# A change to a kernel

A Trainium2 kernel in raw Bass. Each change is traced through the code before it is run; then its result is given, and at the end why.

## The inputs

From the reference program:

~~~python
kernel_name = 'mk_gnn_ffn_d2_gnn_r16_1f936d'
~~~

The reference program's inputs, by name, type and shape:

~~~text
x: float32 [625, 512]
src: int32 [20000]
dst: int32 [20000]
L0_gnn_W_conv: float32 [512, 128]
L0_gnn_b_conv: float32 [128]
L0_gnn_W_lin: float32 [128, 512]
L0_gnn_b_lin: float32 [512]
L0_ffn_Wa: float32 [3, 160, 160]
L0_ffn_ba: float32 [3, 160]
L0_ffn_Ws: float32 [3, 160, 160]
L0_ffn_bs: float32 [3, 160]
L1_gnn_W: float32 [3, 512, 512]
L1_gnn_b: float32 [3, 512]
L1_ffn_Wr: float32 [15, 512]
L1_ffn_br: float32 [15]
L1_ffn_W1: float32 [16, 512, 2048]
L1_ffn_b1: float32 [16, 2048]
L1_ffn_W2: float32 [16, 2048, 512]
L1_ffn_b2: float32 [16, 512]
~~~

## The kernel

This version passes the check below. Parts that the changes do not touch are left out, as marked.

~~~python
from contextlib import ExitStack
import numpy as np
import concourse.bass as bass
from concourse import mybir
F32 = mybir.dt.float32
BF16 = mybir.dt.bfloat16
F16 = mybir.dt.float16
I32 = mybir.dt.int32
U32 = mybir.dt.uint32
ALU = mybir.AluOpType
ACT = mybir.ActivationFunctionType
AX = mybir.AxisListType
N_NODES, DIM, N_EDGES = 625, 512, 20000
NCH = 5
NC = N_NODES // NCH
KD = DIM // 128
HALF = (N_NODES + 1) // 2
NPAD = 2 * HALF
HALVES = ((0, HALF), (HALF, N_NODES))
EPS = 1e-5
RING = 4
GROUP = RING * NC
EG = N_EDGES // GROUP
LAST = NC + 2
SW = NPAD + 2
DW = NC + 1
ACT_D = 2
GE = 160
GM, GT = 128, GE - 128
CASES = 4
NT = CASES + 1
NF = 5
RESULT = 100
NE, HID = 16, 2048
MH = HID // 128
SA, SB_ = 64, 32
ROWS = SA + SB_
FIXED = 2
MORE = (N_NODES - 1) // SA
MAX_PAIRS = NE // 2 + -(-MORE // 2)
TAB = 2 * MAX_PAIRS
ZROWS = 5 * NCH * ROWS
assert (TAB + 1) * SA + NE * SB_ + SA <= ZROWS
ROUND = 12582912.0
FREE_BANKS = ((0, 1), (2, 5), (3, 4), (6, 7))
def build(nc, x, src, dst, Wconv, bconv, Wlin, blin, Wa, ba, Ws, bs, Wg, bg, Wr, br, W1, b1, W2, b2, out):
    ctx = ExitStack()
    with ctx:
        ctx.enter_context(nc.allow_non_contiguous_dma(reason="small bias columns"))
        def sb(name, shape, dt=F32):
            return ctx.enter_context(nc.sbuf_tensor(name, shape, dt))
        def sem(name):
            return ctx.enter_context(nc.semaphore(name))
# ... lines 54 to 56 left out
        xn = sb("xn", [128, NCH, DIM])
        XT = sb("XT", [128, 4 * NPAD])
        H = sb("H", [128, NCH * DIM])
        FB = sb("FB", [128, 4 * NPAD])
        C = sb("C", [128, NCH, NPAD])
        G = sb("G", [128, KD * DIM])
        ident = sb("ident", [128, 128])
# ... lines 64 to 69 left out
        iota = sb("iota", [128, NPAD], F16)
# ... lines 71 to 81 left out
        w3_T = sb("w3_T", [128, NT, 2 * CASES])
        feat = sb("feat", [128, NCH, NF, 2])
        small = sb("small", [128, 760])
        gidx = sb("gidx", [128, NCH], U32)
        ranges = sb("ranges", [1, 3, NCH], I32)
        npairs_t = sb("npairs_t", [1, 1], I32)
        home = small[:, 728:744]
        thr = small[:, 640:656]
        tab = small[0:1, 656:656 + 2 * (TAB + 2)].bitcast(I32).rearrange("p (a t) -> p a t", a=2)
        P = ctx.enter_context(nc.psum_tensor("P", [128, 8, 512], F32))
        sqd = H[:, 1512:1512 + ACT_D * DW // 2].bitcast(BF16).rearrange("p (r n) -> p r n", r=ACT_D)
        S = H[:, 0:RING * SW // 2].bitcast(BF16).rearrange("p (r n) -> p r n", r=RING)
        D = H[:, RING * SW // 2:RING * (SW + DW) // 2].bitcast(BF16).rearrange("p (r n) -> p r n", r=RING)
# ... lines 95 to 116 left out
        def ffn_features(layer, t):
            if t < CASES:
                return (FB if layer else XT)[:, t * N_NODES:(t + 1) * N_NODES]
            return H[:, layer * N_NODES:(layer + 1) * N_NODES]
        def ffn_group(g):
            layer, h, t = g // (2 * NT), g // NT % 2, g % NT
            return (layer, t) + HALVES[h]
# ... lines 124 to 129 left out
        xTB = H[:, 2048:2048 + KD * SB_].rearrange("p (k s) -> p k s", k=KD)
        hT = FB[:, 0:MH * SA].rearrange("p (m s) -> p m s", m=MH)
        hTB = FB[:, MH * SA:MH * ROWS].rearrange("p (m s) -> p m s", m=MH)
        xr = [XT[0:SA, b * DIM:(b + 1) * DIM] for b in range(2)]
        xrB = FB[0:SB_, MH * ROWS:MH * ROWS + DIM]
        y_sb = XT[:, 1024:1280]
        y_sbB = XT[:, 1280:1280 + DIM]
        sel = XT[:, 1792:1792 + NCH * SA].rearrange("p (c s) -> p c s", c=NCH)
        b1_nat = G[0:4 * NE, 0:DIM]
        b1T = G[:, 512:768]
        bT = [G[:, 768 + b * MH:768 + (b + 1) * MH] for b in range(2)]
        b2_sb = G[0:NE, 1024:1024 + DIM]
        bsel = G[0:NE, 1536:1536 + SA]
        maps = C[:, :, :].rearrange("p c n -> p (c n)")
        key_row, slot_of, slot_ofB = (maps[:, i * NPAD:i * NPAD + N_NODES] for i in range(3))
        part, part64, part32, part_t = (small[:, 756 + i:757 + i] for i in range(4))
        x_dram = nc.dram_tensor("x_rows", [ZROWS, DIM], F32, kind="Internal").ap()
        def sv(at, *dims):
            n = int(np.prod(dims))
            v = small[:, at:at + n]
            names = " ".join(f"d{i}" for i in range(len(dims)))
            if len(dims) > 1:
                v = v.rearrange(f"p ({names}) -> p {names}", **{f"d{i}": d for i, d in enumerate(dims)})
            return v
        leaf = sv(150, NCH, NE)
        keys = sv(716, NCH)
        oh16 = small[:, 230:230 + NCH * NE // 2].bitcast(BF16).rearrange("p (c e) -> p c e", e=NE)
        s_edges, s_x, s_wconv, s_blin, s_cols = (sem(n) for n in ("edges_in", "x_in", "wconv_in", "blin_in", "cols_in"))
        s_wlin, s_ffnw, s_win, s_gw, s_bg2 = (sem(n) for n in ("wlin_in", "ffnw_in", "win_in", "gnnw_in", "bg2_in"))
        s_w1 = [sem(f"w1_in{b}") for b in range(2)]
        s_w2 = [[sem(f"w2_in{b}_{q}") for q in range(4)] for b in range(2)]
        s_xr = [sem(f"tile_rows_in{b}") for b in range(2)]
        s_iota, s_ident, s_rev, s_ones, s_loops, s_winz = (sem(n) for n in
            ("iota_ready", "ident_ready", "rev_ready", "ones_ready", "loops_ready", "win_cleared"))
        s_pool = sem("pool_chain")
        s_zero, s_yz = sem("zeros_ready"), sem("zeros_stored")
        s_dve = sem("dve_chain")
        s_var, s_std, s_ln = sem("var_ready"), sem("std_ready"), sem("layernorm_ready")
        s_tp, s_tpc = sem("transposed"), sem("transposed_copied")
# ... lines 169 to 176 left out
        s_feat, s_fT, s_fTc, s_wmid, s_wmidc = (sem(n) for n in ("feat_ready", "featT", "featT_copied", "wmid_T", "wmid_copied"))
        s_fm, s_fd, s_fa, s_y3 = sem("ffn_mm"), sem("ffn_dve_copied"), sem("ffn_act_copied"), sem("ffn_out_ready")
        s_fTz = sem("inputs_cleared")
        s_keys, s_sel = sem("row_keys_ready"), sem("tile0_selector_ready")
        s_y3c, s_wint = sem("ffn_out_copied"), sem("win_tail_copied")
        s_xsum = sem("x1_plus_norm")
        s_gh, s_ghc, s_ga, s_gac, s_x3 = (sem(n) for n in ("gnn_h", "gnn_h_copied", "gnn_agg", "gnn_agg_copied", "x3_ready"))
        s_lg, s_oh, s_rank, s_table = (sem(n) for n in ("logits", "onehot16", "ranks", "table_ready"))
        s_wrz, s_fold, s_lgT, s_lgc = (sem(n) for n in ("router_cleared", "fold_ready", "logits_by_feature", "logits_copied"))
        s_scat, s_b2, s_b1, s_b1T, s_b1Tc = (sem(n) for n in
            ("rows_scattered", "b2_in", "b1_in", "b1_transposed", "b1_copied"))
        s_krow, s_slot, s_bsel, s_comb, s_add = (sem(n) for n in
            ("key_rows", "slot_map_ready", "bias_selector_ready", "rows_combined", "rows_added"))
        s_xT, s_xTc = sem("tile_transposed"), sem("tile_copied")
        s_h, s_hc, s_hT, s_gelu, s_l2 = (sem(n) for n in ("hidden_bank", "hidden_copied", "hidden_transposed", "gelu_done", "expert_out"))
        s_bTc, s_ycp, s_w1u = sem("tile_bias_copied"), sem("y_copied"), sem("w1_rows_used")
        s_xrB, s_xTB, s_xTBc, s_hB, s_hBc, s_hTB, s_geluB, s_l2B = (sem(n) for n in ("more_rows_in", "more_transposed",
            "more_copied", "more_hidden", "more_hidden_copied", "more_hidden_transposed", "more_gelu", "more_out"))
        s_fin, s_out = sem("final_ready"), sem("out_stored")
        block = ctx.enter_context(nc.Block())
        ALL_CHUNKS = ((0, NCH),)
        LAST_CHUNKS = ((0, 3), (3, 4), (4, 5))
        def rows16(n):
            return ((0, n // 16 * 16), (n // 16 * 16, n))
        n_zero, n_ffnw = [0], [0]
        @block.sync
        def _(sp):
            for i, e in enumerate((src, dst)):
                sp.dma_start(ei[:, i, :], e.rearrange("(g e) -> g e", e=GROUP)).then_inc(s_edges, 16)
            xv = x.rearrange("(c p) d -> p c d", p=NC)
            for a, b in rows16(NC):
                sp.dma_start(xs[a:b, :, :], xv[a:b]).then_inc(s_x, 16)
            sp.dma_start(wconv, Wconv.rearrange("(k p) n -> p k n", p=128)).then_inc(s_wconv, 16)
            sp.wait_ge(s_zero, 1)
            blk = ROWS * NCH
            for at in range(0, ZROWS, blk):
                sp.dma_start(x_dram[at:at + blk, :].rearrange("(p c) n -> p c n", p=ROWS), xn[0:ROWS, :, :]).then_inc(s_yz, 16)
                n_zero[0] += 16
            sp.dma_start(bconv_c[:, :], bconv.rearrange("(p a) -> p a", a=1)).then_inc(s_cols, 16)
            for l in range(2):
                sp.dma_start(bg_c[:, l, :], bg[l, :].rearrange("(k p) -> p k", p=128)).then_inc(s_cols, 16)
            sp.dma_start(br_b[0:NC, :], br.rearrange("(a n) -> a n", a=1).to_broadcast([NC, 15])).then_inc(s_cols, 16)
            for q, (w, b) in enumerate(((Wa, ba), (Ws, bs))):
                loads = [(wnat[:, q, :], w[1, 0:GM, 0:GM]),
# ... lines 221 to 256 left out
            for l in range(3):
# ... lines 258 to 260 left out
                if l == 0:
                    sp.dma_start(bg2_b[0:NC, :], bg[2:3, :].to_broadcast([NC, DIM])).then_inc(s_bg2, 16)
            sp.wait_ge(s_gh, NCH * 3)
            sp.dma_start(b1_nat, b1.rearrange("e (q n) -> (e q) n", q=4)).then_inc(s_b1, 16)
            sp.dma_start(b2_sb, b2).then_inc(s_b2, 16)
            def load_rows(b, i):
                at = sp.value_load(tab[0:1, 1, bass.ds(i, 1)], min_val=0, max_val=ZROWS - SA)
                sp.dma_start(xr[b], x_dram[bass.ds(at, SA), :]).then_inc(s_xr[b], 16)
            sp.wait_ge(s_table, 1)
            sp.wait_ge(s_scat, 16 * NCH)
            load_rows(1, 1)
            load_rows(0, 2)
            last = sp.value_load(npairs_t[0:1, 0:1], min_val=NE // 2 - 1, max_val=MAX_PAIRS - 1)
            at = sp.value_load(tab[0:1, 1, bass.ds(2 * last, 1)], min_val=0, max_val=ZROWS - ROWS)
            sp.dma_start(xrB, x_dram[bass.ds(at + SA, SB_), :]).then_inc(s_xrB, 16)
            with sp.Fori(0, last) as p:
                for b in range(2):
                    done = 2 * p + b + 1
                    e = sp.value_load(tab[0:1, 0, bass.ds(done + 1, 1)], min_val=0, max_val=NE - 1)
                    for k in range(KD):
                        if k < KD - 1:
                            sp.wait_ge(s_w1u, (done - 1) * (KD - 1) + k + 1)
                        else:
                            sp.wait_ge(s_h, done * 2)
                        sp.dma_start(w1_sb[b][:, k, :], W1[bass.ds(e, 1), k * 128:(k + 1) * 128, :].rearrange("a p n -> (a p) n")).then_inc(s_w1[b], 16)
                    sp.wait_ge(s_xT, done + 1)
                    load_rows(1 - b, done + 2)
                    for q in range(4):
                        sp.wait_ge(s_l2, 4 * (done - 1) + q + 1)
                        sp.dma_start(w2_sb[b][:, 4 * q:4 * q + 4, :],
                                     W2[bass.ds(e, 1), q * DIM:(q + 1) * DIM, :].rearrange("a (p m) n -> p (a m) n", p=128)).then_inc(s_w2[b][q], 16)
            for c in range(NCH):
                sp.wait_ge(s_fin, c + 1)
# ... lines 294 to 297 left out
        def _(pool):
            n = [0]
            def link(ins):
                n[0] += 1
                ins.then_inc(s_pool, 1)
                pool.wait_ge(s_pool, n[0])
            nc.gpsimd.iota(iota_i[:, :], pattern=[[1, NPAD]], base=0, channel_multiplier=0).then_inc(s_iota, 1)
            nc.gpsimd.iota(part_i, pattern=[[0, 1]], base=0, channel_multiplier=1)
            nc.gpsimd.iota(rev_i, pattern=[[0, NCH * 4], [-1, 16]], base=16, channel_multiplier=0).then_inc(s_rev, 1)
            nc.gpsimd.memset(wnat[:, 4, :], 0.0)
            nc.gpsimd.memset(w3_T[:, :, :], 0.0)
            nc.gpsimd.memset(wr_T[:, :, :], 0.0).then_inc(s_wrz, 1)
            nc.gpsimd.memset(xn[:, :, :], 0.0).then_inc(s_zero, 1)
            link(nc.gpsimd.memset(ident[:, :], 0.0))
            nc.gpsimd.affine_select(out=ident[:, :], in_=ident[:, :], compare_op=ALU.not_equal, fill=1.0, base=0,
                                    pattern=[[-1, 128]], channel_multiplier=1).then_inc(s_ident, 1)
            nc.gpsimd.memset(ones[:, :], 1.0).then_inc(s_ones, 1)
            link(nc.gpsimd.memset(ones16[:, :], 1.0))
            nc.gpsimd.affine_select(out=tri16[:, :], in_=ones16[:, :], compare_op=ALU.is_gt, fill=0.0, base=0,
                                    pattern=[[1, 128]], channel_multiplier=-1).then_inc(s_ones, 1)
            nc.gpsimd.memset(S[:, :, NPAD:SW], 1.0).then_inc(s_ones, 1)
            link(nc.gpsimd.memset(loops[:, :], 0.0))
            nc.gpsimd.affine_select(out=ident16, in_=ident16, compare_op=ALU.not_equal, fill=1.0, base=0,
                                    pattern=[[-1, NC]], channel_multiplier=1).then_inc(s_loops, 1)
            nc.gpsimd.memset(G[:, 1024:1024 + 4 * GE], 0.0).then_inc(s_winz, 1)
            pool.wait_ge(s_blk, NCH)
            nc.gpsimd.memset(fT, 0.0).then_inc(s_fTz, 1)
            pool.wait_ge(s_fTc, 1)
            nc.gpsimd.tensor_tensor(xs[0:NC, :, :], xs[0:NC, :, :], xn[0:NC, :, :], ALU.add).then_inc(s_xsum, 1)
            pool.wait_ge(s_keys, 1)
            for c in range(NCH):
                nc.gpsimd.indirect_dma_start(out=x_dram[:, :], out_offset=bass.IndirectOffsetOnAxis(ap=gidx[0:NC, c:c + 1], axis=0),
                                             in_=xn[0:NC, c, :], in_offset=None).then_inc(s_scat, 16)
        @block.scalar
        def _(act):
            batch_no = [0]
            def sqrt_var(batches=ALL_CHUNKS):
                for first, end in batches:
                    batch_no[0] += 1
                    act.wait_ge(s_var, batch_no[0])
                    nc.scalar.activation(rstd[0:NC, first:end], rstd[0:NC, first:end], ACT.Sqrt).then_inc(s_std, 1)
            tp_no = [0]
            def copy_chunk(c, bank):
                tp_no[0] += 1
                act.wait_ge(s_tp, tp_no[0])
                nc.scalar.activation(XTn[:, :, c * NC:(c + 1) * NC], P[:, bank, 0:KD * NC].rearrange("p (k n) -> p k n", k=KD),
                                     ACT.Copy).then_inc(s_tpc, 1)
            def copy_transposed(bank=0):
                for c in range(NCH):
                    copy_chunk(c, bank + c)
# ... lines 348 to 368 left out
            def into_c(t):
                b0, cols = 2 * (t % 3), slice(t * NC, (t + 1) * NC)
                act.wait_ge(s_turned, t + 1)
                nc.scalar.activation(C[0:NC, 0:4, cols], P[0:NC, b0, 0:4 * NC].rearrange("p (m n) -> p m n", m=4), ACT.Copy)
                nc.scalar.activation(C[0:NC, 4, cols], P[0:NC, b0 + 1, 0:NC], ACT.Copy).then_inc(s_A, 1)
# ... lines 374 to 462 left out
        def _(pe):
            def keep_warm(n, data, bank=7):
                for _ in range(n):
                    nc.tensor.matmul(P[:, bank, 0:DIM], ident[0:NC, :], data, start=True, stop=True)
# ... lines 467 to 502 left out
            def turn_block(t):
                pe.wait_ge(s_ct, t + 1)
                for m in range(NCH):
                    tr = nc.tensor.transpose(P[0:NC, 2 * (t % 3) + m // 4, (m % 4) * NC:(m % 4 + 1) * NC],
                                             ct[t % 2][:, m * NC:(m + 1) * NC], ident[0:NC, 0:NC])
                tr.then_inc(s_turned, 1)
            def transpose_chunk(c, bank):
                for k in range(KD):
                    t = nc.tensor.transpose(P[:, bank, k * NC:(k + 1) * NC], xn[0:NC, c, k * 128:(k + 1) * 128], ident[0:NC, 0:NC])
                t.then_inc(s_tp, 1)
            def conv_chunk(c, bank, at):
                pe.wait_ge(s_tpc, c + 1)
                for k in range(KD):
                    mm = nc.tensor.matmul(P[0:NC, bank, at:at + 128], XTn[:, k, c * NC:(c + 1) * NC],
                                          wconv[:, k, :], start=(k == 0), stop=(k == KD - 1))
                if c >= 3:
                    mm.then_inc(s_h0, 1)
# ... lines 520 to 546 left out
            def transpose_norm(bank=0):
                ln_no[0] += 1
                for c in range(NCH):
                    pe.wait_ge(s_ln, (ln_no[0] - 1) * NCH + c + 1)
                    transpose_chunk(c, bank + c)
# ... lines 552 to 610 left out
            def gnn_h(l, first=False):
                pe.wait_ge(s_gw, 16 * (l + 1))
                for c in range(NCH):
                    if first:
                        pe.wait_ge(s_tpc, NCH + c + 1)
                    for k in range(KD):
                        if not first and c == 0 and k in (0, KD - 1):
                            pe.wait_ge(s_gac, l * (2 * KD) - (2 if k == 0 else 0))
                        mm = nc.tensor.matmul(P[0:NC, c, :], XTn[:, k, c * NC:(c + 1) * NC], Gw[:, k, :], start=(k == 0), stop=(k == KD - 1))
                    mm.then_inc(s_gh, 1)
# ... lines 621 to 638 left out
            def logits(bank, a, b):
                for k in range(KD):
                    mm = nc.tensor.matmul(P[32 * k:32 * (k + 1), bank, 0:b - a], wr_T[:, k, :], XTn[:, k, a:b], start=True, stop=True)
                mm.then_inc(s_lgT, 1)
            def logit_rows(c):
                return nc.tensor.matmul(P[0:NC, 1, c * 16:(c + 1) * 16], lgT[:, c * NC:(c + 1) * NC], fold, start=True, stop=True)
# ... lines 645 to 666 left out
            mm.then_inc(s_rank, 1)
            pe.wait_ge(s_b1, 16)
            for r in range(4):
                t = nc.tensor.transpose(P[:, 5, r * 4 * NE:(r + 1) * 4 * NE], b1_nat.rearrange("p (n r) -> p r n", r=4)[:, r, :], ident[0:4 * NE, 0:4 * NE])
            t.then_inc(s_b1T, 1)
            def transpose_rows(b):
                for k in range(KD):
                    t = nc.tensor.transpose(P[:, 6, k * SA:(k + 1) * SA], xr[b][:, k * 128:(k + 1) * 128], ident[0:SA, 0:SA])
                t.then_inc(s_xT, 1)
            keep_warm(4, xn[0:NC, 0, :], bank=4)
            pe.wait_ge(s_sel, 1)
            for k in range(KD):
                for c in range(NCH):
                    mm = nc.tensor.matmul(P[:, 6, k * SA:(k + 1) * SA], xn[0:NC, c, k * 128:(k + 1) * 128], sel[0:NC, c, :],
                                          start=(c == 0), stop=(c == NCH - 1))
            mm.then_inc(s_xT, 1)
            for c in range(NCH):
                mm = nc.tensor.matmul(P[:, 2 + 2 * (c // 4), (c % 4) * NC:(c % 4 + 1) * NC], keys[0:NC, c:c + 1].to_broadcast([NC, 128]),
                                      ident[0:NC, 0:NC], start=True, stop=True)
            mm.then_inc(s_krow, 1)
            pe.wait_ge(s_b2, 16)
            pe.wait_ge(s_table, 1)
            last = pe.value_load(npairs_t[0:1, 0:1], min_val=NE // 2 - 1, max_val=MAX_PAIRS - 1)
            def combine(c, banks, more=False):
                for g in range(2):
                    mm = nc.tensor.matmul(P[0:NC, banks[g], 0:256], slot_of[g * SA:(g + 1) * SA, c * NC:(c + 1) * NC],
                                          y_sb[g * SA:(g + 1) * SA, :], start=True, stop=not more, skip_group_check=more)
                if more:
                    for g in range(2):
                        mm = nc.tensor.matmul(P[0:NC, banks[g], 0:256], slot_ofB[:, c * NC:(c + 1) * NC],
                                              y_sbB[:, g * 256:(g + 1) * 256], start=False, stop=True, skip_group_check=True)
                mm.then_inc(s_comb, 1)
            def tile(p, b, end=False):
                i = 2 * p + b
                more = end and b == 0
                def combine_last(c):
                    if c == 0:
                        pe.wait_ge(s_slot, i + 1)
                        pe.wait_ge(s_ycp, i + 1)
                    pe.wait_ge(s_add, 5 * i + c + 1)
                    combine(c, (2, 5), more=end and b == 1)
# ... lines 708 to 711 left out
                def first_a(h, k):
                    for g in range(2):
                        mm = nc.tensor.matmul(P[g * SA:(g + 1) * SA, h, :], xT[b][:, k, :], w1a[:, k, h, g],
                                              start=(k == 0), stop=(k == KD - 1))
                    if k == KD - 1:
                        mm.then_inc(s_h, 1)
                    elif h == 1:
                        mm.then_inc(s_w1u, 1)
                def first_b(k):
                    for g in range(4):
                        mm = nc.tensor.matmul(P[g * SB_:(g + 1) * SB_, 2, :], xTB[:, k, :], w1b[:, k, g],
                                              start=(k == 0), stop=(k == KD - 1))
                    if k == KD - 1:
                        mm.then_inc(s_hB, 1)
                def turn(to, h):
                    for j in range(4):
                        t = nc.tensor.transpose(P[:, to, j * 128:(j + 1) * 128], h_sb[:, h, j * 128:(j + 1) * 128], ident[:, :])
                    return t
# ... lines 730 to 738 left out
                    if k == 0:
                        pe.wait_ge(s_hc, 2 * i + 1)
                        turn(3, 0).then_inc(s_hT, 1)
                if not (end and b):
                    pe.wait_ge(s_xr[1 - b], 16 * (p + 1))
                if not more:
                    combine_last(0)
                pe.wait_ge(s_hc, 2 * i + 2)
                turn(4, 1).then_inc(s_hT, 1)
                if not (end and b):
                    transpose_rows(1 - b)
                if not more:
                    combine_last(1)
                def second_a(q):
                    pe.wait_ge(s_w2[b][q], 16 * (p + 1))
                    if q == 0:
                        pe.wait_ge(s_bsel, i + 1)
                        for g in range(2):
                            nc.tensor.matmul(P[g * SA:(g + 1) * SA, 7, 0:256], bsel, b2_sb[:, g * 256:(g + 1) * 256], start=True, stop=False)
                    pe.wait_ge(s_gelu, 4 * i + q + 1)
                    for m in range(4 * q, 4 * q + 4):
                        for g in range(2):
                            mm = nc.tensor.matmul(P[g * SA:(g + 1) * SA, 7, 0:256], hT[:, m, :], w2_sb[b][:, m, g * 256:(g + 1) * 256],
                                                  start=False, stop=(m == MH - 1))
                    mm.then_inc(s_l2, 1)
                def second_b(q):
                    if q == 0:
                        for g in range(4):
                            nc.tensor.matmul(P[g * SB_:(g + 1) * SB_, 5, 0:128], bsel[:, 0:SB_], b2_sb[:, g * 128:(g + 1) * 128], start=True, stop=False)
                    pe.wait_ge(s_geluB, q + 1)
                    for m in range(4 * q, 4 * q + 4):
                        for g in range(4):
                            mm = nc.tensor.matmul(P[g * SB_:(g + 1) * SB_, 5, 0:128], hTB[:, m, :], w2_sb[b][:, m, g * 128:(g + 1) * 128],
                                                  start=False, stop=(m == MH - 1))
                    return mm
# ... lines 774 to 788 left out
                if more:
                    for q in range(4):
                        mm = second_b(q)
                    mm.then_inc(s_l2B, 1)
            with pe.Fori(0, last) as p:
                for b in range(2):
                    tile(p, b)
            pe.wait_ge(s_xrB, 16)
            for k in range(KD):
                t = nc.tensor.transpose(P[:, 1, k * SB_:(k + 1) * SB_], xrB[:, k * 128:(k + 1) * 128], ident[0:SB_, 0:SB_])
            t.then_inc(s_xTB, 1)
            for b in range(2):
                tile(last, b, end=True)
            pe.wait_ge(s_slot, 2 * last + 3)
            pe.wait_ge(s_ycp, 2 * last + 3)
            pe.wait_ge(s_add, 10 * last + 11)
            for c in range(NCH):
                if c == 4:
# ... lines 807 to 809 left out
        def _(dve):
            n = [0]
            def link(ins):
                n[0] += 1
                ins.then_inc(s_dve, 1)
                dve.wait_ge(s_dve, n[0])
# ... lines 816 to 860 left out
            def onehots(t):
                lo_g = dve.value_load(ranges[0:1, 0, t:t + 1], min_val=0, max_val=EG - 1)
                length = dve.value_load(ranges[0:1, 1, t:t + 1], min_val=1, max_val=EG)
                base = dve.value_load(ranges[0:1, 2, t:t + 1], min_val=0, max_val=NCH * EG)
                even = t * NC - t % 2
                with dve.Fori(0, length) as u:
                    for j in range(RING):
                        dve.wait_ge(s_used, (base + u) * RING + j + 1)
                        hot = ts(S[0:NC, j, 0:NPAD], iota[0:NC, :], ef[0:NC, 0, j, bass.ds(lo_g + u, 1)], None, ALU.is_equal)
                        if j >= ACT_D:
                            hot = ts(D[0:NC, j, :], iota[0:NC, even:even + DW], ef[0:NC, 1, j, bass.ds(lo_g + u, 1)], None, ALU.is_equal)
                        hot.then_inc(s_onehot, 1)
            def invert(t):
                dve.wait_ge(s_sq, t + 1)
                nc.vector.reciprocal(dis_c[0:NC, t:t + 1], dis_c[0:NC, t:t + 1]).then_inc(s_disc, 1)
            batch_no = [0]
            def norm(chunk_ready=None, batches=ALL_CHUNKS):
                for first, end in batches:
                    for c in range(first, end):
                        if chunk_ready:
                            chunk_ready(c)
                        last = nc.vector.bn_stats(stats[0:NC, c, :], xs[0:NC, c, :])
                    link(last)
                    for c in range(first, end):
                        last = nc.vector.bn_aggr(mv[0:NC, c, :], stats[0:NC, c, :])
                    link(last)
                    ts(rstd[0:NC, first:end], mv[0:NC, first:end, 1], EPS, None, ALU.add).then_inc(s_var, 1)
                    batch_no[0] += 1
                    dve.wait_ge(s_std, batch_no[0])
                    link(nc.vector.reciprocal(rstd[0:NC, first:end], rstd[0:NC, first:end]))
                    for c in range(first, end):
                        ts(xn[0:NC, c, :], xs[0:NC, c, :], mv[0:NC, c, 0:1], rstd[0:NC, c:c + 1], ALU.subtract, ALU.mult).then_inc(s_ln, 1)
            onehots(0)
            dve.wait_ge(s_x, 32)
            dve.wait_ge(s_yz, n_zero[0])
            norm()
            for t in range(1, NCH):
                onehots(t)
# ... lines 899 to 911 left out
            def x1_chunk(c):
                dve.wait_ge(s_lin, c + 1)
                tt(xs[0:NC, c, :], xs[0:NC, c, :], P[0:NC, c, :], ALU.add).then_inc(s_x1, 1)
                dve.wait_ge(s_x1, c + 1)
# ... lines 916 to 971 left out
            def x3_chunk(c):
                dve.wait_ge(s_ga, 4 * KD + c + 1)
                link(tt(xn[0:NC, c, :], P[0:NC, (5 + c) % 8, :], bg2_b[0:NC, :], ALU.add))
                stt(xs[0:NC, c, :], xn[0:NC, c, :], 0.0, xs[0:NC, c, :], ALU.max, ALU.add).then_inc(s_x3, 1)
                dve.wait_ge(s_x3, c + 1)
# ... lines 977 to 1022 left out
            link(tt(val[0:NC], val[0:NC], rank, ALU.add))
            link(tt(val[0:NC], val[0:NC], leaf[0:NC], ALU.mult))
            link(nc.vector.tensor_reduce(le[0:NC, :], val[0:NC], AX.X, ALU.add))
            nc.vector.tensor_copy(gidx[0:NC, :], le[0:NC, :]).then_inc(s_keys, 1)
            tt(sel[0:NC], iota[0:NC, 0:SA].unsqueeze(1).to_broadcast([NC, NCH, SA]),
               le[0:NC, :].unsqueeze(2).to_broadcast([NC, NCH, SA]), ALU.is_equal).then_inc(s_sel, 1)
            link(ts(more[:, 0:5], iota[:, 0:5], 2.0, cnt16[:, NE - 1:NE], ALU.mult, ALU.is_lt))
            link(nc.vector.tensor_reduce(more[:, 5:6], more[:, 0:5], AX.X, ALU.add))
# ... lines 1031 to 1047 left out
            link(tt(tmp[:, 3:4], last2, tmp[:, 0:1], ALU.subtract))
            link(stt(pos, one, tmp[:, 3:4], iota[:, 0:TAB + 2], ALU.mult, ALU.add))
            link(stt(eidf, one, tmp[:, 2:3], eid, ALU.mult, ALU.add))
            nc.vector.tensor_copy(tab[0:1, 0, :], eidf[0:1, :])
            link(ts(row, pos, float(NE), float(SB_), ALU.min, ALU.mult))
            link(stt(one, pos, float(SA), row, ALU.mult, ALU.add))
            nc.vector.tensor_copy(tab[0:1, 1, :], one[0:1, :]).then_inc(s_table, 1)
            dve.wait_ge(s_b1T, 1)
            nc.vector.tensor_copy(b1T.rearrange("p (e r) -> p r e", r=4), P[:, 5, 0:256].rearrange("p (r e) -> p r e", r=4)).then_inc(s_b1Tc, 1)
            def copy_inputs(i, b):
                dve.wait_ge(s_xT, i + 1)
                nc.vector.tensor_copy(xT[b], P[:, 6, 0:KD * SA].rearrange("p (k s) -> p k s", k=KD)).then_inc(s_xTc, 1)
            dve.wait_ge(s_table, 1)
            copy_inputs(0, 0)
            dve.wait_ge(s_b1Tc, 1)
            last = dve.value_load(npairs_t[0:1, 0:1], min_val=NE // 2 - 1, max_val=MAX_PAIRS - 1)
            dve.wait_ge(s_krow, 1)
            nc.vector.tensor_copy(key_row[:, 0:4 * NC], P[:, 2, 0:4 * NC])
# ... lines 1066 to 1071 left out
            dve.sem_inc(s_add, 1)
            def tile_copies(p, b, end=False):
                i = 2 * p + b
                e = dve.value_load(tab[0:1, 0, bass.ds(i, 1)], min_val=0, max_val=NE - 1)
                for t in range(2):
                    dve.wait_ge(s_h, 2 * i + t + 1)
                    nc.vector.tensor_copy(h_sb[:, t, :].rearrange("p (r n) -> p r n", r=4), P[:, t, :].rearrange("p (n r) -> p r n", r=4)).then_inc(s_hc, 1)
                    if t == 0:
                        nc.vector.tensor_copy(bT[b], b1T[:, bass.ds(e * MH, MH)]).then_inc(s_bTc, 1)
                        ts(bsel, part[0:NE, :].to_broadcast([NE, SA]), eidf[0:NE, bass.ds(i, 1)], None, ALU.is_equal).then_inc(s_bsel, 1)
                if end and b == 0:
                    dve.wait_ge(s_hB, 1)
                    nc.vector.tensor_copy(h_sb[:, 2, :].rearrange("p (r n) -> p r n", r=4), P[:, 2, :].rearrange("p (n r) -> p r n", r=4)).then_inc(s_hBc, 1)
                if not (end and b):
                    copy_inputs(i + 1, 1 - b)
                for c in range(NCH):
                    dve.wait_ge(s_comb, 5 * i + c + 1)
                    for g in range(2):
                        half = xs[0:NC, c, g * 256:(g + 1) * 256]
                        add = tt(half, half, P[0:NC, (2, 5)[g], 0:256], ALU.add)
                    add.then_inc(s_add, 1)
                if end and b == 0:
                    ts(slot_ofB, key_row, slotB[:, bass.ds(i, 1)], None, ALU.is_equal)
                ts(slot_of, key_row, slotA[:, bass.ds(i, 1)], None, ALU.is_equal).then_inc(s_slot, 1)
            with dve.Fori(0, last) as p:
                for b in range(2):
                    tile_copies(p, b)
            dve.wait_ge(s_xTB, 1)
            nc.vector.tensor_copy(xTB, P[:, 1, 0:KD * SB_].rearrange("p (k s) -> p k s", k=KD)).then_inc(s_xTBc, 1)
            for b in range(2):
                tile_copies(last, b, end=True)
            for c in range(NCH):
                dve.wait_ge(s_comb, 10 * last + 11 + c)
                for g in range(2):
                    half = xs[0:NC, c, g * 256:(g + 1) * 256]
                    add = tt(half, half, P[0:NC, FREE_BANKS[c % 4][g], 0:256], ALU.add)
                add.then_inc(s_fin, 1)
_INS = ["x", "src", "dst", "L0_gnn_W_conv", "L0_gnn_b_conv", "L0_gnn_W_lin", "L0_gnn_b_lin", "L0_ffn_Wa", "L0_ffn_ba",
        "L0_ffn_Ws", "L0_ffn_bs", "L1_gnn_W", "L1_gnn_b", "L1_ffn_Wr", "L1_ffn_br", "L1_ffn_W1", "L1_ffn_b1",
        "L1_ffn_W2", "L1_ffn_b2"]
def kernel(**inputs):
# ... lines 1113 to 1118 left out
    for name in _INS:
        a = _np.ascontiguousarray(inputs[name])
        arrays[f"in_{name}"] = a
        args.append(nc.dram_tensor(f"in_{name}", a.shape, _mybir.dt.from_np(a.dtype), kind="ExternalInput").ap())
    args.append(nc.dram_tensor("out_0", (N_NODES, DIM), _mybir.dt.float32, kind="ExternalOutput").ap())
# ... lines 1124 to 1127 left out
~~~

## The check

Each version is built for the chip and then run in the instruction-level simulator with its race detector on. The run must end, and the outputs must be finite and agree with the reference within bounds. A version can fail by a data race, a semaphore race, a deadlock, NaN or inf, wrong values, a read of memory that it has not written, or a refusal by the build. The simulator fills memory that was never written with NaN and refuses most reads of bytes that still belong to an earlier tile.

## Change 1, to the kernel above

~~~diff
--- before.py
+++ after.py
@@ -39,8 +39,6 @@
 MORE = (N_NODES - 1) // SA
 MAX_PAIRS = NE // 2 + -(-MORE // 2)
 TAB = 2 * MAX_PAIRS
-ZROWS = 5 * NCH * ROWS
-assert (TAB + 1) * SA + NE * SB_ + SA <= ZROWS
 ROUND = 12582912.0
 FREE_BANKS = ((0, 1), (2, 5), (3, 4), (6, 7))
 def build(nc, x, src, dst, Wconv, bconv, Wlin, blin, Wa, ba, Ws, bs, Wg, bg, Wr, br, W1, b1, W2, b2, out):
@@ -82,12 +80,12 @@
         w3_T = sb("w3_T", [128, NT, 2 * CASES])
         feat = sb("feat", [128, NCH, NF, 2])
         small = sb("small", [128, 760])
-        gidx = sb("gidx", [128, NCH], U32)
         ranges = sb("ranges", [1, 3, NCH], I32)
         npairs_t = sb("npairs_t", [1, 1], I32)
         home = small[:, 728:744]
         thr = small[:, 640:656]
-        tab = small[0:1, 656:656 + 2 * (TAB + 2)].bitcast(I32).rearrange("p (a t) -> p a t", a=2)
+        tab = small[0:1, 656:656 + TAB + 2].bitcast(I32)
+        off = small[:, 722:727]
         P = ctx.enter_context(nc.psum_tensor("P", [128, 8, 512], F32))
         sqd = H[:, 1512:1512 + ACT_D * DW // 2].bitcast(BF16).rearrange("p (r n) -> p r n", r=ACT_D)
         S = H[:, 0:RING * SW // 2].bitcast(BF16).rearrange("p (r n) -> p r n", r=RING)
@@ -130,11 +128,10 @@
         xTB = H[:, 2048:2048 + KD * SB_].rearrange("p (k s) -> p k s", k=KD)
         hT = FB[:, 0:MH * SA].rearrange("p (m s) -> p m s", m=MH)
         hTB = FB[:, MH * SA:MH * ROWS].rearrange("p (m s) -> p m s", m=MH)
-        xr = [XT[0:SA, b * DIM:(b + 1) * DIM] for b in range(2)]
-        xrB = FB[0:SB_, MH * ROWS:MH * ROWS + DIM]
         y_sb = XT[:, 1024:1280]
         y_sbB = XT[:, 1280:1280 + DIM]
         sel = XT[:, 1792:1792 + NCH * SA].rearrange("p (c s) -> p c s", c=NCH)
+        selB = XT[:, 0:NCH * SB_].rearrange("p (c s) -> p c s", c=NCH)
         b1_nat = G[0:4 * NE, 0:DIM]
         b1T = G[:, 512:768]
         bT = [G[:, 768 + b * MH:768 + (b + 1) * MH] for b in range(2)]
@@ -143,7 +140,6 @@
         maps = C[:, :, :].rearrange("p c n -> p (c n)")
         key_row, slot_of, slot_ofB = (maps[:, i * NPAD:i * NPAD + N_NODES] for i in range(3))
         part, part64, part32, part_t = (small[:, 756 + i:757 + i] for i in range(4))
-        x_dram = nc.dram_tensor("x_rows", [ZROWS, DIM], F32, kind="Internal").ap()
         def sv(at, *dims):
             n = int(np.prod(dims))
             v = small[:, at:at + n]
@@ -158,11 +154,10 @@
         s_wlin, s_ffnw, s_win, s_gw, s_bg2 = (sem(n) for n in ("wlin_in", "ffnw_in", "win_in", "gnnw_in", "bg2_in"))
         s_w1 = [sem(f"w1_in{b}") for b in range(2)]
         s_w2 = [[sem(f"w2_in{b}_{q}") for q in range(4)] for b in range(2)]
-        s_xr = [sem(f"tile_rows_in{b}") for b in range(2)]
         s_iota, s_ident, s_rev, s_ones, s_loops, s_winz = (sem(n) for n in
             ("iota_ready", "ident_ready", "rev_ready", "ones_ready", "loops_ready", "win_cleared"))
         s_pool = sem("pool_chain")
-        s_zero, s_yz = sem("zeros_ready"), sem("zeros_stored")
+        s_wz = sem("ffn_weights_cleared")
         s_dve = sem("dve_chain")
         s_var, s_std, s_ln = sem("var_ready"), sem("std_ready"), sem("layernorm_ready")
         s_tp, s_tpc = sem("transposed"), sem("transposed_copied")
@@ -177,20 +172,20 @@
         s_feat, s_fT, s_fTc, s_wmid, s_wmidc = (sem(n) for n in ("feat_ready", "featT", "featT_copied", "wmid_T", "wmid_copied"))
         s_fm, s_fd, s_fa, s_y3 = sem("ffn_mm"), sem("ffn_dve_copied"), sem("ffn_act_copied"), sem("ffn_out_ready")
         s_fTz = sem("inputs_cleared")
-        s_keys, s_sel = sem("row_keys_ready"), sem("tile0_selector_ready")
+        s_sel, s_selB = sem("tile_selector_ready"), sem("more_selector_ready")
         s_y3c, s_wint = sem("ffn_out_copied"), sem("win_tail_copied")
         s_xsum = sem("x1_plus_norm")
         s_gh, s_ghc, s_ga, s_gac, s_x3 = (sem(n) for n in ("gnn_h", "gnn_h_copied", "gnn_agg", "gnn_agg_copied", "x3_ready"))
         s_lg, s_oh, s_rank, s_table = (sem(n) for n in ("logits", "onehot16", "ranks", "table_ready"))
         s_wrz, s_fold, s_lgT, s_lgc = (sem(n) for n in ("router_cleared", "fold_ready", "logits_by_feature", "logits_copied"))
-        s_scat, s_b2, s_b1, s_b1T, s_b1Tc = (sem(n) for n in
-            ("rows_scattered", "b2_in", "b1_in", "b1_transposed", "b1_copied"))
+        s_b2, s_b1, s_b1T, s_b1Tc = (sem(n) for n in
+            ("b2_in", "b1_in", "b1_transposed", "b1_copied"))
         s_krow, s_slot, s_bsel, s_comb, s_add = (sem(n) for n in
             ("key_rows", "slot_map_ready", "bias_selector_ready", "rows_combined", "rows_added"))
         s_xT, s_xTc = sem("tile_transposed"), sem("tile_copied")
         s_h, s_hc, s_hT, s_gelu, s_l2 = (sem(n) for n in ("hidden_bank", "hidden_copied", "hidden_transposed", "gelu_done", "expert_out"))
         s_bTc, s_ycp, s_w1u = sem("tile_bias_copied"), sem("y_copied"), sem("w1_rows_used")
-        s_xrB, s_xTB, s_xTBc, s_hB, s_hBc, s_hTB, s_geluB, s_l2B = (sem(n) for n in ("more_rows_in", "more_transposed",
+        s_xTB, s_xTBc, s_hB, s_hBc, s_hTB, s_geluB, s_l2B = (sem(n) for n in ("more_transposed",
             "more_copied", "more_hidden", "more_hidden_copied", "more_hidden_transposed", "more_gelu", "more_out"))
         s_fin, s_out = sem("final_ready"), sem("out_stored")
         block = ctx.enter_context(nc.Block())
@@ -198,7 +193,7 @@
         LAST_CHUNKS = ((0, 3), (3, 4), (4, 5))
         def rows16(n):
             return ((0, n // 16 * 16), (n // 16 * 16, n))
-        n_zero, n_ffnw = [0], [0]
+        n_ffnw = [0]
         @block.sync
         def _(sp):
             for i, e in enumerate((src, dst)):
@@ -207,11 +202,7 @@
             for a, b in rows16(NC):
                 sp.dma_start(xs[a:b, :, :], xv[a:b]).then_inc(s_x, 16)
             sp.dma_start(wconv, Wconv.rearrange("(k p) n -> p k n", p=128)).then_inc(s_wconv, 16)
-            sp.wait_ge(s_zero, 1)
-            blk = ROWS * NCH
-            for at in range(0, ZROWS, blk):
-                sp.dma_start(x_dram[at:at + blk, :].rearrange("(p c) n -> p c n", p=ROWS), xn[0:ROWS, :, :]).then_inc(s_yz, 16)
-                n_zero[0] += 16
+            sp.wait_ge(s_wz, 1)
             sp.dma_start(bconv_c[:, :], bconv.rearrange("(p a) -> p a", a=1)).then_inc(s_cols, 16)
             for l in range(2):
                 sp.dma_start(bg_c[:, l, :], bg[l, :].rearrange("(k p) -> p k", p=128)).then_inc(s_cols, 16)
@@ -263,28 +254,18 @@
             sp.wait_ge(s_gh, NCH * 3)
             sp.dma_start(b1_nat, b1.rearrange("e (q n) -> (e q) n", q=4)).then_inc(s_b1, 16)
             sp.dma_start(b2_sb, b2).then_inc(s_b2, 16)
-            def load_rows(b, i):
-                at = sp.value_load(tab[0:1, 1, bass.ds(i, 1)], min_val=0, max_val=ZROWS - SA)
-                sp.dma_start(xr[b], x_dram[bass.ds(at, SA), :]).then_inc(s_xr[b], 16)
             sp.wait_ge(s_table, 1)
-            sp.wait_ge(s_scat, 16 * NCH)
-            load_rows(1, 1)
-            load_rows(0, 2)
             last = sp.value_load(npairs_t[0:1, 0:1], min_val=NE // 2 - 1, max_val=MAX_PAIRS - 1)
-            at = sp.value_load(tab[0:1, 1, bass.ds(2 * last, 1)], min_val=0, max_val=ZROWS - ROWS)
-            sp.dma_start(xrB, x_dram[bass.ds(at + SA, SB_), :]).then_inc(s_xrB, 16)
             with sp.Fori(0, last) as p:
                 for b in range(2):
                     done = 2 * p + b + 1
-                    e = sp.value_load(tab[0:1, 0, bass.ds(done + 1, 1)], min_val=0, max_val=NE - 1)
+                    e = sp.value_load(tab[0:1, bass.ds(done + 1, 1)], min_val=0, max_val=NE - 1)
                     for k in range(KD):
                         if k < KD - 1:
                             sp.wait_ge(s_w1u, (done - 1) * (KD - 1) + k + 1)
                         else:
                             sp.wait_ge(s_h, done * 2)
                         sp.dma_start(w1_sb[b][:, k, :], W1[bass.ds(e, 1), k * 128:(k + 1) * 128, :].rearrange("a p n -> (a p) n")).then_inc(s_w1[b], 16)
-                    sp.wait_ge(s_xT, done + 1)
-                    load_rows(1 - b, done + 2)
                     for q in range(4):
                         sp.wait_ge(s_l2, 4 * (done - 1) + q + 1)
                         sp.dma_start(w2_sb[b][:, 4 * q:4 * q + 4, :],
@@ -305,9 +286,8 @@
             nc.gpsimd.iota(part_i, pattern=[[0, 1]], base=0, channel_multiplier=1)
             nc.gpsimd.iota(rev_i, pattern=[[0, NCH * 4], [-1, 16]], base=16, channel_multiplier=0).then_inc(s_rev, 1)
             nc.gpsimd.memset(wnat[:, 4, :], 0.0)
-            nc.gpsimd.memset(w3_T[:, :, :], 0.0)
+            nc.gpsimd.memset(w3_T[:, :, :], 0.0).then_inc(s_wz, 1)
             nc.gpsimd.memset(wr_T[:, :, :], 0.0).then_inc(s_wrz, 1)
-            nc.gpsimd.memset(xn[:, :, :], 0.0).then_inc(s_zero, 1)
             link(nc.gpsimd.memset(ident[:, :], 0.0))
             nc.gpsimd.affine_select(out=ident[:, :], in_=ident[:, :], compare_op=ALU.not_equal, fill=1.0, base=0,
                                     pattern=[[-1, 128]], channel_multiplier=1).then_inc(s_ident, 1)
@@ -324,10 +304,6 @@
             nc.gpsimd.memset(fT, 0.0).then_inc(s_fTz, 1)
             pool.wait_ge(s_fTc, 1)
             nc.gpsimd.tensor_tensor(xs[0:NC, :, :], xs[0:NC, :, :], xn[0:NC, :, :], ALU.add).then_inc(s_xsum, 1)
-            pool.wait_ge(s_keys, 1)
-            for c in range(NCH):
-                nc.gpsimd.indirect_dma_start(out=x_dram[:, :], out_offset=bass.IndirectOffsetOnAxis(ap=gidx[0:NC, c:c + 1], axis=0),
-                                             in_=xn[0:NC, c, :], in_offset=None).then_inc(s_scat, 16)
         @block.scalar
         def _(act):
             batch_no = [0]
@@ -669,17 +645,15 @@
             for r in range(4):
                 t = nc.tensor.transpose(P[:, 5, r * 4 * NE:(r + 1) * 4 * NE], b1_nat.rearrange("p (n r) -> p r n", r=4)[:, r, :], ident[0:4 * NE, 0:4 * NE])
             t.then_inc(s_b1T, 1)
-            def transpose_rows(b):
+            def select(i):
+                pe.wait_ge(s_sel, i + 1)
                 for k in range(KD):
-                    t = nc.tensor.transpose(P[:, 6, k * SA:(k + 1) * SA], xr[b][:, k * 128:(k + 1) * 128], ident[0:SA, 0:SA])
-                t.then_inc(s_xT, 1)
+                    for c in range(NCH):
+                        mm = nc.tensor.matmul(P[:, 6, k * SA:(k + 1) * SA], xn[0:NC, c, k * 128:(k + 1) * 128], sel[0:NC, c, :],
+                                              start=(c == 0), stop=(c == NCH - 1))
+                mm.then_inc(s_xT, 1)
             keep_warm(4, xn[0:NC, 0, :], bank=4)
-            pe.wait_ge(s_sel, 1)
-            for k in range(KD):
-                for c in range(NCH):
-                    mm = nc.tensor.matmul(P[:, 6, k * SA:(k + 1) * SA], xn[0:NC, c, k * 128:(k + 1) * 128], sel[0:NC, c, :],
-                                          start=(c == 0), stop=(c == NCH - 1))
-            mm.then_inc(s_xT, 1)
+            select(0)
             for c in range(NCH):
                 mm = nc.tensor.matmul(P[:, 2 + 2 * (c // 4), (c % 4) * NC:(c % 4 + 1) * NC], keys[0:NC, c:c + 1].to_broadcast([NC, 128]),
                                       ident[0:NC, 0:NC], start=True, stop=True)
@@ -739,14 +713,12 @@
                     if k == 0:
                         pe.wait_ge(s_hc, 2 * i + 1)
                         turn(3, 0).then_inc(s_hT, 1)
-                if not (end and b):
-                    pe.wait_ge(s_xr[1 - b], 16 * (p + 1))
                 if not more:
                     combine_last(0)
                 pe.wait_ge(s_hc, 2 * i + 2)
                 turn(4, 1).then_inc(s_hT, 1)
                 if not (end and b):
-                    transpose_rows(1 - b)
+                    select(i + 1)
                 if not more:
                     combine_last(1)
                 def second_a(q):
@@ -793,9 +765,11 @@
             with pe.Fori(0, last) as p:
                 for b in range(2):
                     tile(p, b)
-            pe.wait_ge(s_xrB, 16)
+            pe.wait_ge(s_selB, 1)
             for k in range(KD):
-                t = nc.tensor.transpose(P[:, 1, k * SB_:(k + 1) * SB_], xrB[:, k * 128:(k + 1) * 128], ident[0:SB_, 0:SB_])
+                for c in range(NCH):
+                    t = nc.tensor.matmul(P[:, 1, k * SB_:(k + 1) * SB_], xn[0:NC, c, k * 128:(k + 1) * 128], selB[0:NC, c, :],
+                                         start=(c == 0), stop=(c == NCH - 1))
             t.then_inc(s_xTB, 1)
             for b in range(2):
                 tile(last, b, end=True)
@@ -892,7 +866,6 @@
                         ts(xn[0:NC, c, :], xs[0:NC, c, :], mv[0:NC, c, 0:1], rstd[0:NC, c:c + 1], ALU.subtract, ALU.mult).then_inc(s_ln, 1)
             onehots(0)
             dve.wait_ge(s_x, 32)
-            dve.wait_ge(s_yz, n_zero[0])
             norm()
             for t in range(1, NCH):
                 onehots(t)
@@ -1023,7 +996,6 @@
             link(tt(val[0:NC], val[0:NC], rank, ALU.add))
             link(tt(val[0:NC], val[0:NC], leaf[0:NC], ALU.mult))
             link(nc.vector.tensor_reduce(le[0:NC, :], val[0:NC], AX.X, ALU.add))
-            nc.vector.tensor_copy(gidx[0:NC, :], le[0:NC, :]).then_inc(s_keys, 1)
             tt(sel[0:NC], iota[0:NC, 0:SA].unsqueeze(1).to_broadcast([NC, NCH, SA]),
                le[0:NC, :].unsqueeze(2).to_broadcast([NC, NCH, SA]), ALU.is_equal).then_inc(s_sel, 1)
             link(ts(more[:, 0:5], iota[:, 0:5], 2.0, cnt16[:, NE - 1:NE], ALU.mult, ALU.is_lt))
@@ -1048,10 +1020,13 @@
             link(tt(tmp[:, 3:4], last2, tmp[:, 0:1], ALU.subtract))
             link(stt(pos, one, tmp[:, 3:4], iota[:, 0:TAB + 2], ALU.mult, ALU.add))
             link(stt(eidf, one, tmp[:, 2:3], eid, ALU.mult, ALU.add))
-            nc.vector.tensor_copy(tab[0:1, 0, :], eidf[0:1, :])
+            nc.vector.tensor_copy(tab[0:1, :], eidf[0:1, :]).then_inc(s_table, 1)
             link(ts(row, pos, float(NE), float(SB_), ALU.min, ALU.mult))
             link(stt(one, pos, float(SA), row, ALU.mult, ALU.add))
-            nc.vector.tensor_copy(tab[0:1, 1, :], one[0:1, :]).then_inc(s_table, 1)
+            def selector(to, n, i, first):
+                link(ts(off[0:NC, :], keys[0:NC, :], one[0:NC, bass.ds(i, 1)], float(first), ALU.subtract, ALU.subtract))
+                return tt(to[0:NC], iota[0:NC, 0:n].unsqueeze(1).to_broadcast([NC, NCH, n]),
+                          off[0:NC, :].unsqueeze(2).to_broadcast([NC, NCH, n]), ALU.is_equal)
             dve.wait_ge(s_b1T, 1)
             nc.vector.tensor_copy(b1T.rearrange("p (e r) -> p r e", r=4), P[:, 5, 0:256].rearrange("p (r e) -> p r e", r=4)).then_inc(s_b1Tc, 1)
             def copy_inputs(i, b):
@@ -1059,6 +1034,7 @@
                 nc.vector.tensor_copy(xT[b], P[:, 6, 0:KD * SA].rearrange("p (k s) -> p k s", k=KD)).then_inc(s_xTc, 1)
             dve.wait_ge(s_table, 1)
             copy_inputs(0, 0)
+            selector(sel, SA, 1, 0).then_inc(s_sel, 1)
             dve.wait_ge(s_b1Tc, 1)
             last = dve.value_load(npairs_t[0:1, 0:1], min_val=NE // 2 - 1, max_val=MAX_PAIRS - 1)
             dve.wait_ge(s_krow, 1)
@@ -1072,7 +1048,7 @@
             dve.sem_inc(s_add, 1)
             def tile_copies(p, b, end=False):
                 i = 2 * p + b
-                e = dve.value_load(tab[0:1, 0, bass.ds(i, 1)], min_val=0, max_val=NE - 1)
+                e = dve.value_load(tab[0:1, bass.ds(i, 1)], min_val=0, max_val=NE - 1)
                 for t in range(2):
                     dve.wait_ge(s_h, 2 * i + t + 1)
                     nc.vector.tensor_copy(h_sb[:, t, :].rearrange("p (r n) -> p r n", r=4), P[:, t, :].rearrange("p (n r) -> p r n", r=4)).then_inc(s_hc, 1)
@@ -1084,6 +1060,8 @@
                     nc.vector.tensor_copy(h_sb[:, 2, :].rearrange("p (r n) -> p r n", r=4), P[:, 2, :].rearrange("p (n r) -> p r n", r=4)).then_inc(s_hBc, 1)
                 if not (end and b):
                     copy_inputs(i + 1, 1 - b)
+                    if not (end and b == 0):
+                        selector(sel, SA, i + 2, 0).then_inc(s_sel, 1)
                 for c in range(NCH):
                     dve.wait_ge(s_comb, 5 * i + c + 1)
                     for g in range(2):
@@ -1096,6 +1074,7 @@
             with dve.Fori(0, last) as p:
                 for b in range(2):
                     tile_copies(p, b)
+            selector(selB, SB_, 2 * last, SA).then_inc(s_selB, 1)
             dve.wait_ge(s_xTB, 1)
             nc.vector.tensor_copy(xTB, P[:, 1, 0:KD * SB_].rearrange("p (k s) -> p k s", k=KD)).then_inc(s_xTBc, 1)
             for b in range(2):
~~~

### Trace

1. The diff, hunk by hunk.
- Constants: `ZROWS` and its assert go.
- Views: `gidx` goes. `tab` becomes one row of `small`, and `off = small[:, 722:727]` is new.
- `xr` and `xrB` go. `selB` is new at `XT[:, 0:160]`. The DRAM tensor `x_dram` goes.
- Semaphores: `s_xr, s_zero, s_yz, s_keys, s_scat, s_xrB` go. `s_wz` and `s_selB` are new, and `s_sel` now counts tiles.
- sync: the zero stores and row loads go, and `wait_ge(s_wz, 1)` replaces `wait_ge(s_zero, 1)`.
- gpsimd: the `xn` memset and the scatter go. The `w3_T` memset increments `s_wz`.
- tensor: `transpose_rows` becomes `select(i)` into bank 6. The extra rows are selected by `selB` into bank 1.
- vector: `s_yz` wait removed, `s_table` moved earlier, `selector` added before, inside and after the Fori loop.

2. Layout in `small`. `MORE = 624 // 64 = 9`, so `MAX_PAIRS = 8 + 5 = 13`, `TAB = 26`, and a row holds 28 entries. The new `tab` covers columns 656 to 683, where the old one reached 711. `keys` covers 716 to 720, `off` 722 to 726, and `home` starts at 728. The printed views do not overlap.

3. Layout in `XT`, which is 2504 columns wide. `selB` is 0 to 159, `y_sb` 1024 to 1279, `y_sbB` 1280 to 1791 and `sel` 1792 to 2111. `selB` sits where `xr` was, and those loads are gone. No printed expert-phase view collides.

4. Does losing the `xn` memset leave a read unwritten? Printed reads take `xn[0:NC, ...]`, which `norm` writes. The stores that read `xn` as zeros went together with the memset, so the `s_yz` wait guarded nothing else on `xn`. The calls of `keep_warm` in the omitted lines cannot be judged. The printed one follows `norm`.

5. Does `s_wz` still cover the clears? The order is `memset(wnat[:, 4, :])`, then `memset(w3_T).then_inc(s_wz, 1)`. Each Q7 core starts an instruction only after finishing its share of the one before, and completion needs all eight cores, so `s_wz` at 1 covers `wnat` as well. `wr_T` has its own `s_wrz`. Its consumer is in omitted lines.

6. `s_table` now fires on `tensor_copy(tab[0:1, :], eidf[0:1, :])`. `eidf` is written under `link` just before. `one` is finished later, also under `link`, and only DVE uses it afterwards in the printed lines. The readers on sync and PE take `tab` and `npairs_t`. The write of `npairs_t` is left out.

7. Value of the selector. Old table row 1 was `one = 64*pos + 32*min(pos, 16)`, the row offset in `x_dram`, and `gidx` was `le`. Tile `i` held keys `one[i]` to `one[i] + 63`, and the extra rows began at `one + 64`. `off = keys - one[i] - first` compared with `iota` picks the same rows, provided `keys` holds the values of `le`. PE already forms `key_row` from `keys` after waiting on `s_sel`, so they exist by then. Matmul of `xn` with the one-hot gives the transposed rows, as tile 0 already did. Arithmetic closes.

8. Counts for `s_sel`. The tile 0 selector makes it 1 and the preloop `selector(sel, SA, 1, 0)` makes it 2. Tile `i` in the loop adds one for tile `i + 2`.
- Trip p=0: tile 0 on PE runs `select(1)`, needing 2. Tile 1 runs `select(2)`, needing 3, supplied by DVE tile 0.
- Middle, p=3, b=0: `i = 6`, `select(7)` needs 8. DVE tile 5 made the total 8.
- End, b=0: `i = 2*last`, `select(i + 1)` needs `2*last + 2`, exactly the total after the loop. `not (end and b == 0)` stops the extra one.

The counts agree, and no cycle appears here.

9. Can DVE overwrite `sel` while PE reads it? Before each rewrite, `copy_inputs(i + 1, ...)` waits `s_xT >= i + 2`, incremented by the last matmul of `select(i + 1)`. The write for tile `i + 2` follows it. That same wait protects bank 6 reads. Closed.

10. `selB`: DVE writes it after the loop and increments `s_selB`. PE waits for 1, writes bank 1, and increments `s_xTB`. DVE waits on that next. Bank 1's previous reader was the `h_sb` copy for t=1, whose `s_hc` PE waited for in the preceding tile. Closed.

11. Is the read of `off` inside `selector` ordered behind its write? The body is `link(ts(off[0:NC, :], ...))` followed by `tt(to[0:NC], ..., off[0:NC, :]...)`. `link` is `n[0] += 1; ins.then_inc(s_dve, 1); dve.wait_ge(s_dve, n[0])`. `n[0]` is a Python number fixed when the body is emitted. Let `s_dve` be N on entry to `dve.Fori(0, last)`.
- Trip p=0, b=0: increment to N+1, wait for N+1. It orders the pair.
- p=0, b=1: increment to N+2, wait for N+2. Ordered.
- Trip p=1, b=0: the emitted wait is still N+1, while `s_dve` is already N+2 before this `ts` finishes. The wait passes at once.
- p=1, b=1: wait N+2, value already at least N+2. It passes at once.
- Last trip, p = last-1: the counter is around N + 2*last, the waits are unchanged.

`last` is at least `NE // 2 - 1 = 7`, so trip p=1 always runs. The other printed waits in this loop use `i`, which depends on `p`. These two do not.

12. Does another wait rescue the pair? Nothing stands between `ts(off)` and `tt`. The wait in `copy_inputs` precedes `ts`, and `s_comb` comes after `tt`. The Trainium skill's Vector page says that the DRAIN does not make a same-engine read-after-write safe, and gives a semaphore as one remedy. Issue order therefore does not close it. The passing code fits this: `x1_chunk` waits on its own `s_x1`, and the accumulations into `xs` return through `s_comb` and `s_add`.

13. After the loop, `link` in `selector(selB, SB_, 2 * last, SA)` waits for N+3, while `s_dve` stands at least at N+13 with `last = 7`. That pair is also unordered.

14. Is it a deadlock or a semaphore race instead? Stale thresholds are too low, so nothing hangs. Only DVE increments `s_dve`, and no clear is printed. The direct consequence is an unordered write and read of `small[:, 722:727]`. Wrong rows would follow only if the stale `off` were actually used.

15. Forecast: the counts, banks and row arithmetic close, but from the second trip of the DVE loop the write of `off` and its read are ordered by nothing. This happens on every input, since at least seven trips run. The race detector is expected to report that pair first.

Verdict before the run: it fails with a data race (chance of passing: 6 in 100).

### Result

The version failed with a data race.

~~~text
RaceCondition: Single-core race (core 0)
READ(small) without proper synchronization with prior op WRITE(small) which is DVE instruction #554, but this READ is only synchronized with DVE instructions through #552.
Prior Instruction I-3524 : DVE TensorScalarPtr out=[dt.float32@small_set+722:[[760, 125], [1, 5]]] in=[dt.float32@small_set+716:[[760, 125], [1, 5]], dt.float32@small_set:R[DVE_tmp_3529][[760, 125], [1, 1]], 0] op0=AluOpType.subtract reverse0=False op1=AluOpType.subtract reverse1=False apply_transpose=False is_tensor_scalar_addr=False is_scalar_tensor_tensor=False is_tensor_tensor_scan=False negate_second_output=False  update:S[dve_chain]++1
Current Instruction I-3532 : DVE TensorTensor wait:S[dve_chain]>=106 out=[dt.float32@XT_set+1792:[[2504, 125], [1, 320]]] in=[dt.float16@iota_set:[[626, 125], [0, 5], [1, 64]], dt.float32@small_set+722:[[760, 125], [1, 5], [0, 64]]] op=AluOpType.is_equal  update:S[tile_selector_ready]++1
~~~

## Trying a fix

Step 11 found it: I-3524 (DVE instruction #554) writes `off` at `small`+722, and I-3532 reads it behind the frozen `dve_chain` threshold 106, covering only #552. The repair needs a threshold that advances with the tile; step 13's `selB` pair is mended too.

~~~diff
--- before.py
+++ after.py
@@ -174,4 +174,5 @@
         s_fTz = sem("inputs_cleared")
         s_sel, s_selB = sem("tile_selector_ready"), sem("more_selector_ready")
+        s_off = sem("selector_offsets_ready")
         s_y3c, s_wint = sem("ffn_out_copied"), sem("win_tail_copied")
         s_xsum = sem("x1_plus_norm")
@@ -1024,6 +1025,7 @@
             link(ts(row, pos, float(NE), float(SB_), ALU.min, ALU.mult))
             link(stt(one, pos, float(SA), row, ALU.mult, ALU.add))
-            def selector(to, n, i, first):
-                link(ts(off[0:NC, :], keys[0:NC, :], one[0:NC, bass.ds(i, 1)], float(first), ALU.subtract, ALU.subtract))
+            def selector(to, n, i, first, done):
+                ts(off[0:NC, :], keys[0:NC, :], one[0:NC, bass.ds(i, 1)], float(first), ALU.subtract, ALU.subtract).then_inc(s_off, 1)
+                dve.wait_ge(s_off, done)
                 return tt(to[0:NC], iota[0:NC, 0:n].unsqueeze(1).to_broadcast([NC, NCH, n]),
                           off[0:NC, :].unsqueeze(2).to_broadcast([NC, NCH, n]), ALU.is_equal)
@@ -1035,5 +1037,5 @@
             dve.wait_ge(s_table, 1)
             copy_inputs(0, 0)
-            selector(sel, SA, 1, 0).then_inc(s_sel, 1)
+            selector(sel, SA, 1, 0, 1).then_inc(s_sel, 1)
             dve.wait_ge(s_b1Tc, 1)
             last = dve.value_load(npairs_t[0:1, 0:1], min_val=NE // 2 - 1, max_val=MAX_PAIRS - 1)
@@ -1062,5 +1064,5 @@
                     copy_inputs(i + 1, 1 - b)
                     if not (end and b == 0):
-                        selector(sel, SA, i + 2, 0).then_inc(s_sel, 1)
+                        selector(sel, SA, i + 2, 0, i + 2).then_inc(s_sel, 1)
                 for c in range(NCH):
                     dve.wait_ge(s_comb, 5 * i + c + 1)
@@ -1075,5 +1077,6 @@
                 for b in range(2):
                     tile_copies(p, b)
-            selector(selB, SB_, 2 * last, SA).then_inc(s_selB, 1)
+            dve.wait_ge(s_sel, 2 * last + 2)
+            selector(selB, SB_, 2 * last, SA, 2 * last + 2).then_inc(s_selB, 1)
             dve.wait_ge(s_xTB, 1)
             nc.vector.tensor_copy(xTB, P[:, 1, 0:KD * SB_].rearrange("p (k s) -> p k s", k=KD)).then_inc(s_xTBc, 1)
~~~

`s_off` counts 1 before the loop, `i + 2` in tile `i`, and `2 * last + 2` for `selB`, so each read waits for its own write. The added `s_sel` wait also puts the last loop read of `off` before the `selB` rewrite; its total is exactly `2 * last + 2`. One more semaphore replaces some of the six removed. A left-out user of columns 722 to 726, or a hidden later fault, remains the risk. Chance of passing: 86 in 100.

The patched version passed the check.

The run confirms that loop and post-loop selectors pass together under the new `s_off` counts; it was not run on a chip. This cures the fault and keeps the change whole. No run tested the added `s_sel` wait alone, so its need is unproven. The forecast's "some of the six removed" is wrong: seven semaphores went, since `s_xr` held two. Threshold 106 is also not what covers #552: an increment of an earlier trip had met it. By the printed order, counting back from #554, `copy_inputs` is #553 and the second copy into `h_sb` is #552, which the read follows through `s_hc`, PE's `select(i + 1)` and `s_xT`. No other printed `link` call sits in a `Fori` loop.

## Why change 1 failed

The rule comes from the code: a wait inside a runtime loop orders only what its threshold counts in that trip, and `n[0]` is a build-time number. Before the change, every printed use of `link` was in straight-line code, where each threshold equals the count.

A chip would likely be harmed: the Trainium skill's Vector engine page measured stale reads between consecutive DVE ops without a semaphore. This pair was not run on a chip.

The trace in hindsight. The forecast was right, and by the right cause. Step 11 decided it, and step 12 ruled out another wait.

Steps 4, 5 and 6 leave points to omitted lines.

The failing run settles the loop pair only; it stopped before the post-loop pair of step 13. The patched version orders that pair as well. The trace did not ask whether the post-loop rewrite of `off` waits for the last loop read of it. The patched version adds a wait for that.

To carry over. When a helper that waits on a build-time semaphore count is moved or called inside a runtime loop, work out its threshold against the semaphore's value on the second trip and after the loop.
